# A change to a kernel

A Trainium2 kernel in Tile for eight cores. Each change is traced through the code before it is run; then its result is given, and at the end why.

## The inputs

From the reference program:

~~~python
kernel_name = 'mk_prb_d1_jaxref_r4_f3f054'
_drawn_inputs = setup_float32
def setup_float32(seed: int=0):
    np.random.seed(seed)
    _w = jnp.asarray
    def _L0_attn_setup():
        import jax, jax.numpy as jnp
        import numpy as np
        LN_EPS = 1e-05
        def _phi(x):
            return jax.nn.elu(x) + 1.0
        key = jax.random.key(0)
        ks = jax.random.split(key, 5)
        B, N, D = (4, 2048, 256)
        s = 1.0 / np.sqrt(D)
        return {'H': jax.random.normal(ks[0], (B, N, D), dtype=jnp.float32), 'W_qkv': jax.random.normal(ks[1], (3 * D, D), dtype=jnp.float32) * s, 'b_qkv': jax.random.normal(ks[2], (3 * D,), dtype=jnp.float32) * 0.01, 'W_proj': jax.random.normal(ks[3], (D, D), dtype=jnp.float32) * s, 'b_proj': jax.random.normal(ks[4], (D,), dtype=jnp.float32) * 0.01, 'gamma': jnp.ones((D,), dtype=jnp.float32), 'beta': jnp.zeros((D,), dtype=jnp.float32)}
    _L0_attn_in = _L0_attn_setup()
    def _L0_ffn_setup():
        import jax, jax.numpy as jnp
        import numpy as np
        D_IN, D_HID = (256, 1024)
        def _ternary(key, shape):
            return jax.random.randint(key, shape, -1, 2).astype(jnp.float32)
        def _tlin(x, w, s):
            return jnp.einsum('bsi,oi->bso', x, w) * s
        key = jax.random.key(0)
        ks = jax.random.split(key, 12)
        inv = lambda fan: 1.0 / np.sqrt(fan).astype(np.float32)
        return {'x': jax.random.normal(ks[0], (4, 512, D_IN), dtype=jnp.float32), 'w1_w': _ternary(ks[1], (D_HID, D_IN)), 'w1_s': jax.random.uniform(ks[2], (D_HID,), dtype=jnp.float32) * inv(D_IN), 'w2_w': _ternary(ks[3], (D_HID, D_IN)), 'w2_s': jax.random.uniform(ks[4], (D_HID,), dtype=jnp.float32) * inv(D_IN), 'h1_w': _ternary(ks[5], (D_HID, D_HID)), 'h1_s': jax.random.uniform(ks[6], (D_HID,), dtype=jnp.float32) * inv(D_HID), 'h2_w': _ternary(ks[7], (D_HID, D_HID)), 'h2_s': jax.random.uniform(ks[8], (D_HID,), dtype=jnp.float32) * inv(D_HID), 'w3_w': _ternary(ks[9], (D_IN, D_HID)), 'w3_s': jax.random.uniform(ks[10], (D_IN,), dtype=jnp.float32) * inv(D_HID)}
    _L0_ffn_in = _L0_ffn_setup()
    _d = {'L0_attn_H': _L0_attn_in['H'], 'L0_attn_W_qkv': _L0_attn_in['W_qkv'], 'L0_attn_b_qkv': _L0_attn_in['b_qkv'], 'L0_attn_W_proj': _L0_attn_in['W_proj'], 'L0_attn_b_proj': _L0_attn_in['b_proj'], 'L0_attn_gamma': _L0_attn_in['gamma'], 'L0_attn_beta': _L0_attn_in['beta'], 'L0_ffn_w1_w': _L0_ffn_in['w1_w'], 'L0_ffn_w1_s': _L0_ffn_in['w1_s'], 'L0_ffn_w2_w': _L0_ffn_in['w2_w'], 'L0_ffn_w2_s': _L0_ffn_in['w2_s'], 'L0_ffn_h1_w': _L0_ffn_in['h1_w'], 'L0_ffn_h1_s': _L0_ffn_in['h1_s'], 'L0_ffn_h2_w': _L0_ffn_in['h2_w'], 'L0_ffn_h2_s': _L0_ffn_in['h2_s'], 'L0_ffn_w3_w': _L0_ffn_in['w3_w'], 'L0_ffn_w3_s': _L0_ffn_in['w3_s']}
    _x0 = _d['L0_attn_H']
    _d['L0_attn_H'] = jax.random.normal(jax.random.fold_in(jax.random.key(0), 1), (16, 512, 256), dtype=_x0.dtype)
    del _x0
    return _d
def setup_float32(seed=0):
    import zlib
    import numpy as np
    out = dict(_drawn_inputs(seed))
    spreads = {'L0_attn_gamma': (1.0, 0.2), 'L0_attn_beta': (0.0, 0.1)}
    factors = {}
    for name, (base, spread) in spreads.items():
        noise = np.random.default_rng([zlib.crc32(name.encode()), seed]).standard_normal(out[name].shape)
        drawn = base * np.exp(spread * noise) if base else spread * noise
        out[name] = jnp.asarray(drawn.astype(out[name].dtype))
    for name, factor in factors.items():
        out[name] = (out[name] * factor).astype(out[name].dtype)
    return out
def setup_inputs():
    return {k: jnp.asarray(v).astype(jnp.bfloat16) for k, v in setup_float32(0).items()}
~~~

## The kernel

This version passes the check below.

~~~python
from concourse import bass, mybir, masks
from concourse.replica_groups import get_cc_xor_peer_info
F32 = mybir.dt.float32
BF = mybir.dt.bfloat16
ACT = mybir.ActivationFunctionType
ALU = mybir.AluOpType
ET = mybir.EngineType
def input_shard_spec():
    return {"L0_attn_H": (("core_a", "core_b", "hbm"), None, None)}
def kernel(tc, ins, outs):
    nc = tc.nc
    x, out = ins["L0_attn_H"], outs[0]
    PS = bass.MemoryType.PSUM
    pid = nc.sync.snap(nc.sync.partition_id())
    with (
        tc.tile_pool(name="const", bufs=1) as cp,
        tc.tile_pool(name="wt", bufs=1) as wp,
        tc.tile_pool(name="act", bufs=1) as ap,
        tc.tile_pool(name="work", bufs=2) as wk,
        tc.tile_pool(name="dram", bufs=1, space=bass.MemoryType.DRAM) as dp,
        tc.tile_pool(name="psum", bufs=6, space=PS) as pp,
        tc.tile_pool(name="psum2", bufs=2, space=PS) as pq,
        tc.manual_schedule(engines={ET.Pool, ET.SP, ET.PE, ET.Activation, ET.DVE}),
    ):
        xin = ap.tile([128, 2, 4, 256], BF, name="xin")
        xr = x[:, :, :].rearrange("b (p j) d -> b p j d", j=4)
        nc.sync.dma_start(xin[:, 0, 0:2], xr[0][:, 0:2])
        nc.scalar.dma_start(xin[:, 0, 2:4], xr[0][:, 2:4])
        nc.gpsimd.dma_start(xin[:, 1], xr[1])
        mhalf = cp.tile([128, 4], F32, name="mhalf")
        nc.vector.memset(mhalf[:], -0.5)
        epsc = cp.tile([128, 1], F32, name="epsc")
        nc.vector.memset(epsc[:], 1e-5)
        tbl = cp.tile([128, 2], F32, name="tbl")
        nc.scalar.activation(tbl[:, 0:1], epsc[:], ACT.Sqrt, bias=epsc[:])
        ident = cp.tile([128, 128], BF, name="ident")
        masks.make_identity(nc, ident[:])
        mask = cp.tile([128, 128], BF, name="mask")
        nc.gpsimd.memset(mask[:], 1.0)
        nc.gpsimd.affine_select(out=mask[:], in_=mask[:], compare_op=ALU.is_ge, fill=0.0, base=0,
                                pattern=[[-16, 8], [0, 16]], channel_multiplier=1)
        nc.gpsimd.affine_select(out=mask[:], in_=mask[:], compare_op=ALU.is_ge, fill=0.0, base=15,
                                pattern=[[16, 8], [0, 16]], channel_multiplier=-1)
        mask8 = mask[:].rearrange("p (h v) -> p h v", v=16)[:, :, 0]
        junk = cp.tile([128, 512], BF, name="junk")
        nc.vector.memset(junk[:], 0.0)
        vec = cp.tile([16, 128], BF, name="vec")
        vec2 = cp.tile([18, 128], BF, name="vec2")
        nc.scalar.dma_start(vec[0:8, :], ins["L0_ffn_w1_s"][:].rearrange("(a b) -> a b", b=128))
        nc.scalar.dma_start(vec[8:16, :], ins["L0_ffn_w2_s"][:].rearrange("(a b) -> a b", b=128))
        w12 = wp.tile([128, 2, 2, 1024], BF, name="w12")
        wT = {"w1": w12[:, 0], "w2": w12[:, 1]}
        def loadT(key, name, rows, cols, r0=0, part=None, step=None):
            if key not in wT:
                wT[key] = wp.tile([128, cols // 128, rows], BF, name="wT_" + key)
            lo, hi = part or (0, rows)
            step = step or hi - lo
            for c in range(lo, hi, step):
                nc.sync.dma_start_transpose(wT[key][:, :, c : c + step], ins[name][r0 + c : r0 + c + step, :])
        def bcast(name, lo, hi):
            t = cp.tile([128, hi - lo], BF, name="bc_" + name)
            nc.sync.dma_start(t[:], ins[name][lo:hi].partition_broadcast(128))
            return t
        for part in ((0, 256), (256, 512), (512, 1024)):
            loadT("w1", "L0_ffn_w1_w", 1024, 256, part=part)
            loadT("w2", "L0_ffn_w2_w", 1024, 256, part=part)
        nc.sync.dma_start(vec2[0:8, :], ins["L0_ffn_h1_s"][:].rearrange("(a b) -> a b", b=128))
        nc.sync.dma_start(vec2[8:16, :], ins["L0_ffn_h2_s"][:].rearrange("(a b) -> a b", b=128))
        nc.sync.dma_start(vec2[16:18, :], ins["L0_attn_b_qkv"][0:256].rearrange("(a b) -> a b", b=128))
        bkv = bcast("L0_attn_b_qkv", 256, 768)
        beta = bcast("L0_attn_beta", 0, 256)
        loadT("q", "L0_attn_W_qkv", 256, 256)
        loadT("kv", "L0_attn_W_qkv", 512, 256, r0=256)
        loadT("h1", "L0_ffn_h1_w", 1024, 1024, step=256)
        s3 = bcast("L0_ffn_w3_s", 0, 256)
        bproj = bcast("L0_attn_b_proj", 0, 256)
        gamma = bcast("L0_attn_gamma", 0, 256)
        loadT("p", "L0_attn_W_proj", 256, 256)
        loadT("w3", "L0_ffn_w3_w", 256, 1024, step=128)
        loadT("h2", "L0_ffn_h2_w", 1024, 1024, step=256)
        wps = pp.tile([128, 512], F32, name="mm", tag="mm")
        for _ in range(9):
            nc.tensor.matmul(wps[:], junk[:, 0:128], junk[:], start=True, stop=True)
        xn = ap.tile([128, 2, 4, 256], BF, name="xn")
        xnT = ap.tile([128, 2, 2, 512], BF, name="xnT")
        sc = cp.tile([128, 34], F32, name="sc")
        bq1 = cp.tile([128, 2], F32, name="bq1")
        bk1 = cp.tile([128, 256], F32, name="bk1")
        mone = cp.tile([128, 1], F32, name="mone")
        nc.vector.memset(mone[:], -1.0)
        st = wk.tile([128, 8, 6], F32, name="st", bufs=1)
        mv = wk.tile([128, 8, 2], F32, name="mv", bufs=1)
        rs = wk.tile([128, 8], F32, name="rs", bufs=1)
        sd = wk.tile([128, 4], F32, name="sd", bufs=1)
        base = xn
        def ln_stats(b, js):
            for j in js:
                nc.vector.bn_stats(st[:, b * 4 + j], xin[:, b, j])
            for j in js:
                nc.vector.bn_aggr(mv[:, b * 4 + j], st[:, b * 4 + j])
        def ln_norm(b, j):
            i = b * 4 + j
            nc.vector.tensor_scalar(xn[:, b, j], xin[:, b, j], mv[:, i, 0:1], rs[:, i : i + 1],
                                    ALU.subtract, ALU.mult)
        def ln_tr(pt, b, j):
            for k in range(2):
                nc.tensor.transpose(pt[:, k, j % 2 * 128 : j % 2 * 128 + 128], xn[:, b, j, k * 128 : (k + 1) * 128],
                                    ident[:])
        def base_init(b):
            nc.gpsimd.tensor_tensor(base[:, b], base[:, b], xin[:, b], ALU.add)
            nc.gpsimd.tensor_tensor(base[:, b], base[:, b],
                                    beta[:].unsqueeze(1).to_broadcast([128, 4, 256]), ALU.add)
        for g in range(2):
            ln_stats(0, (2 * g, 2 * g + 1))
            nc.scalar.activation(sd[:, 2 * g : 2 * g + 2], mv[:, 2 * g : 2 * g + 2, 1], ACT.Sqrt, bias=epsc[:])
        pv = pp.tile([128, 512], BF, name="mm", tag="mm")
        for g in range(2):
            pt = pq.tile([128, 2, 256], BF, name="small", tag="small")
            nc.vector.reciprocal(rs[:, 2 * g : 2 * g + 2], sd[:, 2 * g : 2 * g + 2])
            for j in (2 * g, 2 * g + 1):
                ln_norm(0, j)
                ln_tr(pt, 0, j)
            if g == 0:
                nc.scalar.copy(xnT[:, :, 0, 0:256], pt[:])
                nc.tensor.transpose(pv[:, 0:16], vec[:], ident[:16, :16])
            else:
                nc.vector.tensor_copy(xnT[:, :, 0, 256:512], pt[:])
        nc.vector.tensor_copy(sc[:, 0:16], pv[:, 0:16])
        nc.scalar.activation(tbl[:, 1:2], epsc[:], ACT.Silu)
        ln_stats(1, range(4))
        ve1 = wk.tile([128, 4], F32, name="ve1", bufs=1)
        nc.vector.tensor_scalar(ve1[:], mv[:, 4:8, 1], 1e-5, None, ALU.add)
        nc.gpsimd.tensor_tensor(rs[:, 4:8], ve1[:], mhalf[:], ALU.pow)
        base_init(0)
        h = ap.tile([128, 2, 8, 512], BF, name="h")
        g1 = ap.tile([128, 2, 8, 512], BF, name="g1")
        g2 = h
        def in_mm(ps, b, m, lo=0, hi=512):
            for w, p in zip(("w1", "w2"), ps):
                for k in range(2):
                    nc.tensor.matmul(p[:, lo:hi], wT[w][:, k, m * 128 : (m + 1) * 128], xnT[:, k, b, lo:hi],
                                     start=k == 0, stop=k == 1)
        def in_act(ps, b, m):
            s = wk.tile([128, 512], BF, name="silu")
            nc.scalar.activation(s[:], ps[0][:], ACT.Silu, scale=sc[:, m : m + 1])
            nc.vector.scalar_tensor_tensor(h[:, b, m], ps[1][:], sc[:, 8 + m : 9 + m], s[:], ALU.mult, ALU.mult)
        def in_ps():
            return [pp.tile([128, 512], F32, name="mm", tag="mm") for _ in range(2)]
        def ffn_in(b, m):
            ps = in_ps()
            in_mm(ps, b, m)
            in_act(ps, b, m)
        def mid_mm(b, w, src, m, lo=0, hi=512):
            p = pp.tile([128, 512], F32, name="mm", tag="mm")
            for k in range(8):
                nc.tensor.matmul(p[:, 0 : hi - lo], wT[w][:, k, m * 128 : (m + 1) * 128], src[:, b, k, lo:hi],
                                 start=k == 0, stop=k == 7)
            return p
        def mid_act(p, b, dst, so, m, lo=0, hi=512):
            nc.scalar.activation(dst[:, b, m, lo:hi], p[:, 0 : hi - lo], ACT.Gelu, scale=sc[:, so + m : so + m + 1])
        def h1(b, m):
            mid_act(mid_mm(b, "h1", h, m), b, g1, 16, m)
        def h2(b, m, lo=0, hi=512):
            mid_act(mid_mm(b, "h2", g1, m, lo, hi), b, g2, 24, m, lo, hi)
        sums = {}
        def weight_sums(w, eng, mps):
            if w not in sums:
                sums[w] = wp.tile([128, 4, 4, 512], BF, name=f"sums_{w}")
            lo, hi = wT[w][:, 0:4], wT[w][:, 4:8]
            a11, a12, a21, a22 = lo[:, :, 0:512], hi[:, :, 0:512], lo[:, :, 512:1024], hi[:, :, 512:1024]
            s1, s2, s3, s4 = [sums[w][:, i] for i in range(4)]
            c = slice(256 * mps[0], 256 * mps[-1] + 256)
            eng.tensor_tensor(s3[:, :, c], a11[:, :, c], a21[:, :, c], ALU.subtract)
            eng.tensor_tensor(s1[:, :, c], a21[:, :, c], a22[:, :, c], ALU.add)
            eng.tensor_tensor(s2[:, :, c], s1[:, :, c], a11[:, :, c], ALU.subtract)
            eng.tensor_tensor(s4[:, :, c], a12[:, :, c], s2[:, :, c], ALU.subtract)
            return (a11, a12, a22, s1, s2, s3, s4)
        def token_sums(src, b, eng, n=256):
            lo, hi = src[:, b, 0:4], src[:, b, 4:8]
            b11, b12, b21, b22 = lo[:, :, 0:n], lo[:, :, n : 2 * n], hi[:, :, 0:n], hi[:, :, n : 2 * n]
            t1, t2, t3, t4 = [wk.tile([128, 4, 256], BF, name=f"t{i}_st")[:, :, 0:n] for i in range(4)]
            def first():
                eng.tensor_tensor(t3, b22, b12, ALU.subtract)
                eng.tensor_tensor(t1, b12, b11, ALU.subtract)
            def second():
                eng.tensor_tensor(t2, b22, t1, ALU.subtract)
                eng.tensor_tensor(t4, b21, t2, ALU.subtract)
            return (b11, b21, b22, t1, t2, t3, t4), first, second
        def prod(out, wgt, tok, mp, first=True, last=True):
            for i in range(2):
                m = 2 * mp + i
                for k in range(4):
                    nc.tensor.matmul(out[:, i], wgt[:, k, m * 128 : (m + 1) * 128], tok[:, k],
                                     start=first and i == 0 and k == 0, stop=last and k == 3, skip_group_check=True)
        pending = []
        def st_step(b, dst, so, ws, ts, mp, n=256, split=False):
            a11, a12, a22, s1, s2, s3, s4 = ws
            b11, b21, b22, t1, t2, t3, t4 = ts
            u2 = wk.tile([128, 2, 256], F32, name="u2")[:, :, 0:n]
            u3 = wk.tile([128, 2, 256], F32, name="u3")[:, :, 0:n]
            c2 = wk.tile([128, 2, 512], F32, name="c2")[:, :, 0 : 2 * n]
            def bank():
                return pp.tile([128, 2, 256], F32, name="mm", tag="mm")[:, :, 0:n]
            old = []
            def late():
                if old:
                    old.pop(0)()
                    return True
                return False
            def gelu(row, lo, hi, src):
                nc.scalar.activation(dst[:, b, row, lo:hi], src, ACT.Gelu, scale=sc[:, so + row : so + row + 1])
            def p1():
                prod(qa, a11, b11, mp, True, False)
                nc.scalar.copy(u2, qa)
            def p2():
                prod(qa, a12, b21, mp, False, True)
            qa = bank()
            if split:
                yield p1
                yield p2
                yield lambda: [gelu(2 * mp + i, 0, n, qa[:, i]) for i in range(2)]
                old[:], pending[:] = pending, []
            else:
                old[:], pending[:] = pending, []
                p1()
                yield
            if late():
                yield
            qb = bank()
            prod(qb, s3, t3, mp, True, False)
            yield
            if late():
                yield
            qc = bank()
            prod(qc, s2, t2, mp)
            nc.vector.tensor_tensor(u2, u2, qc, ALU.add)
            nc.vector.tensor_tensor(u3, u2, qb, ALU.add)
            yield
            if late():
                yield
            if not split:
                p2()
                for i in range(2):
                    gelu(2 * mp + i, 0, n, qa[:, i])
            qd = []
            def c22():
                qd.append(bank())
                prod(qd[0], s1, t1, mp, True, False)
                nc.vector.tensor_tensor(c2[:, :, n : 2 * n], u3, qd[0], ALU.add)
            def c21():
                prod(qb, a22, t4, mp, False, True)
                nc.vector.tensor_tensor(c2[:, :, 0:n], u2, qb, ALU.add)
                for i in range(2):
                    gelu(2 * mp + i + 4, 0, 2 * n, c2[:, i])
            def c12():
                prod(qd[0], s4, b22, mp, False, True)
                nc.vector.tensor_tensor(u2, u2, qd[0], ALU.add)
                for i in range(2):
                    gelu(2 * mp + i, n, 2 * n, u2[:, i])
            pending[:] = [c22, c21, c12]
            if not split:
                yield
        def st_flush():
            for f in pending:
                f()
                yield
            pending[:] = []
        w3s = wT["w3"]
        outb = base
        def w3_mm(ps, b, j, ks):
            for k in ks:
                nc.tensor.matmul(ps[:, 0:256], g2[:, b, k, j * 128 : (j + 1) * 128], w3s[:, k],
                                 start=k == 0, stop=k == 7)
        def w3_end(ps, b, j):
            nc.vector.tensor_tensor(outb[:, b, j], ps[:, 0:256], base[:, b, j], ALU.add)
        def ffn_out(b, j):
            ps = pq.tile([128, 512], F32, name="small", tag="small")
            w3_mm(ps, b, j, range(8))
            w3_end(ps, b, j)
        qT = ap.tile([128, 2, 2, 512], BF, name="qT")
        kk = ap.tile([128, 2, 4, 256], BF, name="kk")
        vv = ap.tile([128, 2, 4, 2, 129], BF, name="vv")
        att = xin
        scr = dp.tile([2, 512, 256], BF, name="scr")
        late_k = []
        def k_finish():
            while late_k:
                late_k.pop()()
        def attn_in(b, g):
            pk, pq_, pv_ = [pp.tile([128, 512], F32, name="mm", tag="mm") for _ in range(3)]
            kb = wk.tile([128, 2, 256], BF, name="kb")
            ek = wk.tile([128, 2, 256], BF, name="ek")
            eq = wk.tile([128, 512], BF, name="eq")
            for c, p in ((0, pk), (256, pv_)):
                for i in range(2):
                    j = 2 * g + i
                    for k in range(2):
                        nc.tensor.matmul(p[:, i * 256 : i * 256 + 256], xnT[:, k, b, j * 128 : (j + 1) * 128],
                                         wT["kv"][:, k, c : c + 256], start=k == 0, stop=k == 1)
                if c == 0:
                    nc.vector.tensor_tensor(kb[:], p[:].rearrange("p (i f) -> p i f", i=2),
                                            bk1[:].unsqueeze(1).to_broadcast([128, 2, 256]), ALU.add)
                    for k in range(2):
                        nc.tensor.matmul(pq_[:], wT["q"][:, k, g * 128 : (g + 1) * 128], xnT[:, k, b],
                                         start=k == 0, stop=k == 1)
                    nc.scalar.activation(eq[:], pq_[:], ACT.Exp, bias=sc[:, 32 + g : 33 + g])
                else:
                    for i in range(2):
                        nc.scalar.copy(vv[:, b, 2 * g + i, :, 0:128],
                                       p[:, i * 256 : i * 256 + 256].rearrange("p (i v) -> p i v", i=2))
            nc.scalar.activation(ek[:], kb[:], ACT.Exp, bias=mone[:])
            k_finish()
            nc.vector.tensor_scalar(eq[:], eq[:], 1.0, None, ALU.min)
            nc.vector.scalar_tensor_tensor(qT[:, b, g], pq_[:], bq1[:, g : g + 1], eq[:], ALU.add, ALU.max)
            def finish():
                nc.vector.tensor_scalar(ek[:], ek[:], 1.0, None, ALU.min)
                nc.vector.tensor_tensor(kk[:, b, 2 * g : 2 * g + 2], ek[:], kb[:], ALU.max)
            late_k.append(finish)
        def attn_mid(b):
            kvbds, k1ss = [], []
            for i in range(2):
                ps = pq.tile([128, 512], F32, name="small", tag="small")
                for j in range(4):
                    nc.tensor.matmul(ps[:, 0:129], kk[:, b, j, i * 128 : (i + 1) * 128], vv[:, b, j, i],
                                     start=j == 0, stop=j == 3)
                k1 = wk.tile([128, 1], F32, name="k1")
                nc.vector.tensor_copy(k1[:], ps[:, 128:129])
                k1s = wk.tile([128, 8], BF, name="k1s")
                nc.vector.tensor_scalar(k1s[:], mask8, k1[:], None, ALU.mult)
                kvf = wk.tile([128, 128], F32, name="kvf")
                nc.vector.scalar_tensor_tensor(kvf[:], bkv[:, 256 + i * 128 : 384 + i * 128], k1[:], ps[:, 0:128],
                                               ALU.mult, ALU.add)
                kvbd = wk.tile([128, 128], BF, name="kvbd")
                nc.vector.tensor_tensor(kvbd[:], kvf[:], mask[:], ALU.mult)
                kvbds.append(kvbd)
                k1ss.append(k1s)
            yield
            pd = pq.tile([128, 512], F32, name="small", tag="small")
            for i in range(2):
                for j in range(4):
                    nc.tensor.matmul(pd[:, j * 16 + i * 8 : j * 16 + i * 8 + 8], qT[:, b, i, j * 128 : (j + 1) * 128],
                                     k1ss[i][:], start=True, stop=True)
            den = wk.tile([128, 64], F32, name="den")
            nc.vector.tensor_scalar(den[:], pd[:, 0:64], 1e-6, None, ALU.max)
            rec = wk.tile([128, 64], F32, name="rec")
            nc.vector.reciprocal(rec[:], den[:])
            yield
            rv = rec[:].rearrange("p (j i h) -> p j i h", j=4, i=2)
            flat = att[:, b].rearrange("p j d -> p (j d)")
            av = flat.rearrange("p (i h j v) -> p j i h v", i=2, h=8, j=4)
            dst = scr[b].rearrange("(h m) (l v) -> h (m l) v", h=16, v=16).rearrange("h (p j) v -> p h (j v)", p=128)
            av4 = flat.rearrange("p (h f) -> p h f", h=16)
            for i in range(2):
                po = pq.tile([128, 4, 128], F32, name="small", tag="small")
                for j in range(4):
                    nc.tensor.matmul(po[:, j], qT[:, b, i, j * 128 : (j + 1) * 128], kvbds[i][:], start=True, stop=True)
                nc.vector.tensor_tensor(av[:, :, i], po[:].rearrange("p j (h v) -> p j h v", h=8),
                                        rv[:, :, i].unsqueeze(3).to_broadcast([128, 4, 8, 16]), ALU.mult)
                nc.sync.dma_start(dst[:, 8 * i : 8 * i + 8], av4[:, 8 * i : 8 * i + 8])
            nc.sync.dma_start_transpose(xnT[:, :, b], scr[b])
            yield
        def attn_out(b):
            t1 = wk.tile([128, 4, 256], F32, name="t1", bufs=1)
            st = wk.tile([128, 4, 6], F32, name="st2", bufs=1)
            mv = wk.tile([128, 4, 2], F32, name="mv2", bufs=1)
            for g in range(2):
                ps = pq.tile([128, 2, 256], F32, name="small", tag="small")
                for jj in range(2):
                    j = 2 * g + jj
                    for i in range(2):
                        nc.tensor.matmul(ps[:, jj], xnT[:, i, b, j::4], wT["p"][:, i, :],
                                         start=i == 0, stop=i == 1)
                nc.vector.tensor_tensor(t1[:, 2 * g : 2 * g + 2], ps[:],
                                        bproj[:].unsqueeze(1).to_broadcast([128, 2, 256]), ALU.add)
                for j in (2 * g, 2 * g + 1):
                    nc.vector.bn_stats(st[:, j], t1[:, j])
                for j in (2 * g, 2 * g + 1):
                    nc.vector.bn_aggr(mv[:, j], st[:, j])
                if g == 0:
                    yield
            ve = wk.tile([128, 4], F32, name="ve")
            nc.vector.tensor_scalar(ve[:], mv[:, :, 1], 1e-5, None, ALU.add)
            r = wk.tile([128, 4], F32, name="rstd")
            nc.gpsimd.tensor_tensor(r[:], ve[:], mhalf[:], ALU.pow)
            yield
            nb = wk.tile([128, 4], F32, name="nb")
            nc.vector.scalar_tensor_tensor(nb[:], mv[:, :, 0], -1.0, r[:], ALU.mult, ALU.mult)
            t2 = wk.tile([128, 4, 256], BF, name="t2", bufs=1)
            for j in range(4):
                nc.scalar.activation(t2[:, j], t1[:, j], ACT.Identity, scale=r[:, j : j + 1], bias=nb[:, j : j + 1])
            yield
            nc.vector.tensor_tensor(t2[:], t2[:], gamma[:].unsqueeze(1).to_broadcast([128, 4, 256]), ALU.mult)
            nc.gpsimd.tensor_tensor(base[:, b], base[:, b], t2[:], ALU.add)
            yield
        early = [in_ps() for _ in range(2)]
        for lo in (0, 256):
            for m in range(2):
                in_mm(early[m], 0, m, lo, lo + 256)
        for m in range(8):
            if m < 2:
                in_act(early[m], 0, m)
            else:
                ffn_in(0, m)
            if m in (2, 3):
                ln_norm(1, 2 * m - 4)
                ln_norm(1, 2 * m - 3)
            if m in (5, 6):
                pt = pq.tile([128, 2, 256], BF, name="small", tag="small")
                ln_tr(pt, 1, 2 * m - 10)
                ln_tr(pt, 1, 2 * m - 9)
                if m == 5:
                    nc.vector.tensor_copy(xnT[:, :, 1, 0:256], pt[:])
                else:
                    nc.scalar.copy(xnT[:, :, 1, 256:512], pt[:])
        base_init(1)
        nc.vector.memset(vv[:, :, :, :, 128:129], 1.0)
        ts0, f, g = token_sums(h, 0, nc.vector)
        for m in range(8):
            ffn_in(1, m)
            if m in (4, 6):
                (f if m == 4 else g)()
            if m == 3:
                pv2 = pq.tile([128, 512], BF, name="small", tag="small")
                nc.tensor.transpose(pv2[:, 0:18], vec2[:], ident[:18, :18])
                nc.vector.tensor_copy(sc[:, 16:34], pv2[:, 0:18])
                nc.vector.tensor_scalar(bq1[:], sc[:, 32:34], 1.0, None, ALU.add)
                nc.vector.tensor_scalar(bk1[:], bkv[:, 0:256], 1.0, None, ALU.add)
        def step(gen):
            next(gen, None)
        ws1 = weight_sums("h1", nc.gpsimd, [1])
        weight_sums("h1", nc.gpsimd, [0])
        ts1, f1, g1_ = token_sums(h, 1, nc.gpsimd)
        f1()
        g1_()
        ws2 = weight_sums("h2", nc.gpsimd, [0])
        weight_sums("h2", nc.gpsimd, [1])
        nc.gpsimd.tensor_tensor(w3s[:], wT["w3"][:], s3[:].unsqueeze(1).to_broadcast([128, 8, 256]), ALU.mult)
        mid0, mid1 = attn_mid(0), attn_mid(1)
        ao0, ao1 = attn_out(0), attn_out(1)
        sa, sb = [st_step(0, g1, 16, ws1, ts0, mp, split=True) for mp in (1, 0)]
        attn_in(0, 0)
        next(sa)()
        attn_in(0, 1)
        next(sb)()
        next(sa)()
        attn_in(1, 0)
        next(sb)()
        attn_in(1, 1)
        k_finish()
        next(sa)()
        next(sb)()
        ts2, f2, g2_ = token_sums(g1, 0, nc.vector)
        ts3, f3, g3_ = token_sums(g1, 1, nc.vector, 224)
        do = lambda gen: lambda: step(gen)
        nop = lambda: None
        fill = [nop] * 52
        for i, fn in {1: do(mid0), 4: do(mid0), 6: do(mid0), 9: do(mid1), 11: do(mid1), 14: do(mid1), 16: f2,
                      20: g2_, 23: do(ao0), 27: do(ao0), 28: f3, 29: do(ao0), 30: g3_,
                      33: do(ao0), 34: do(ao1), 37: do(ao1), 40: do(ao1), 46: do(ao1)}.items():
            fill[i] = fn
        def run(gen):
            for _ in gen:
                if fill:
                    fill.pop(0)()
        run(sa)
        run(sb)
        for mp in (1, 0):
            run(st_step(1, g1, 16, ws1, ts1, mp))
        for mp in (0, 1):
            run(st_step(0, g2, 24, ws2, ts2, mp))
        pieces = [(0, 0, 4)] + [(1, j, j + 1) for j in range(4)]
        groups = [[(1, 8)]] * 4 + [[(1, 4), (4, 8)]]
        ev2 = ap.tile([128, 14, 256], BF, name="ev2")
        dead0 = sums["h1"][:].rearrange("p s k o -> p (s k o)")
        dead1 = w12[:].rearrange("p w k (o f) -> p (w k o) f", f=256)
        every = [[dead0[:, 0 : 7 * 1024].rearrange("p (r f) -> p r f", r=7)]]
        every += [[dead1[:, 0:7]], [dead1[:, 7:14]], [ev2[:, 0:7]], [ev2[:, 7:10], ev2[:, 10:14]]]
        flat = [e for es in every for e in es]
        orr = out[:, :, :].rearrange("(r b) (p j) d -> b p r j d", b=2, j=4)
        with tc.collective(replica_groups=[list(range(8))], shared_outs=flat, sems=len(flat)) as cc:
            sems = iter(cc.sems)
            sem = [[next(sems) for _ in gs] for gs in groups]
            def send(i, cuts=1):
                b, lo, hi = pieces[i]
                n = (hi - lo) * 256 // cuts
                for arm in tc.SwitchCoreId([ET.Pool], n=512):
                    r = arm.logical % 8
                    for gi, (glo, ghi) in enumerate(groups[i]):
                        e = every[i][gi]
                        if r == 0:
                            cc.wait_entry_barrier(synchronizes=[e])
                            total = 0
                            for q in range(glo, ghi):
                                peer = get_cc_xor_peer_info(arm.logical ^ q, q, node_id_4=arm.node_id_4)
                                total += cuts * bin(peer.peer_dma_mask).count("1")
                            cc.wait_inc(sem[i][gi], total, acquire=[e])
                        elif glo <= r < ghi:
                            peer = get_cc_xor_peer_info(arm.logical, r, node_id_4=arm.node_id_4)
                            src = outb[:, b, lo:hi].rearrange("p j d -> p (j d)")
                            for c in range(0, n * cuts, n):
                                cc.remote_dma(e[:, r - glo, c : c + n], src[:, c : c + n], remote_sem=sem[i][gi],
                                              pid=peer.peer_pid, routing_id=peer.peer_routing_id,
                                              dma_engine_mask=peer.peer_dma_mask)
            def store(i, parts):
                b, lo, hi = pieces[i]
                for gi in parts:
                    if gi < 0:
                        nc.sync.dma_start(orr[b][:, 0, lo:hi], outb[:, b, lo:hi], cond=pid == 0)
                        continue
                    glo, ghi = groups[i][gi]
                    nc.sync.dma_start(orr[b][:, glo:ghi, lo:hi].rearrange("p r j d -> p r (j d)"), every[i][gi],
                                      cond=pid == 0)
            run(st_step(1, g2, 24, ws2, ts3, 0, 224))
            for j in range(4):
                ffn_out(0, j)
            send(0)
            store(0, (-1, 0))
            run(st_step(1, g2, 24, ws2, ts3, 1, 224))
            run(st_flush())
            assert not fill
            h2(1, 0, 448, 512)
            for j in range(3):
                ffn_out(1, j)
                send(j + 1)
                store(j + 1, (-1, 0))
            for m in range(1, 8):
                h2(1, m, 448, 512)
            pa, pb = [pq.tile([128, 512], F32, name="small", tag="small") for _ in range(2)]
            for ps, c, ks in ((pa, 0, range(7)), (pb, 128, range(3)), (pa, 0, (7,)), (pb, 128, range(3, 8))):
                for k in ks:
                    nc.tensor.matmul(ps[:, 0:128], g2[:, 1, k, 384:512], w3s[:, k, c : c + 128],
                                     start=k == 0, stop=k == 7)
                if ks[-1] == 7:
                    nc.vector.tensor_tensor(outb[:, 1, 3, c : c + 128], ps[:, 0:128], base[:, 1, 3, c : c + 128],
                                            ALU.add)
            send(4, 2)
            store(4, (-1, 0, 1))
~~~

## The check

Each version is built for the chip and then run in the instruction-level simulator with its race detector on. The run must end, and the outputs must be finite and agree with the reference within bounds. A version can fail by a data race, a semaphore race, a deadlock, NaN or inf, wrong values, a read of memory that it has not written, or a refusal by the build. The simulator fills memory that was never written with NaN and refuses most reads of bytes that still belong to an earlier tile. Tile gives a tile its slot at its first write; tiles of one tag take their slots in the order in which the code first writes them, while other ready work may be reordered; a deadlock over slots is found when the kernel is built.

## Change 1, to the kernel above

~~~diff
--- before.py
+++ after.py
@@ -260,11 +260,6 @@
             pending[:] = [c22, c21, c12]
             if not split:
                 yield
-        def st_flush():
-            for f in pending:
-                f()
-                yield
-            pending[:] = []
         w3s = wT["w3"]
         outb = base
         def w3_mm(ps, b, j, ks):
@@ -453,7 +448,7 @@
         ts3, f3, g3_ = token_sums(g1, 1, nc.vector, 224)
         do = lambda gen: lambda: step(gen)
         nop = lambda: None
-        fill = [nop] * 52
+        fill = [nop] * 49
         for i, fn in {1: do(mid0), 4: do(mid0), 6: do(mid0), 9: do(mid1), 11: do(mid1), 14: do(mid1), 16: f2,
                       20: g2_, 23: do(ao0), 27: do(ao0), 28: f3, 29: do(ao0), 30: g3_,
                       33: do(ao0), 34: do(ao1), 37: do(ao1), 40: do(ao1), 46: do(ao1)}.items():
@@ -516,14 +511,18 @@
             send(0)
             store(0, (-1, 0))
             run(st_step(1, g2, 24, ws2, ts3, 1, 224))
-            run(st_flush())
             assert not fill
             h2(1, 0, 448, 512)
+            for i in (1, 0, 2):
+                pending[i]()
             for j in range(3):
                 ffn_out(1, j)
                 send(j + 1)
                 store(j + 1, (-1, 0))
-            for m in range(1, 8):
+                if j == 0:
+                    for m in (1, 2):
+                        h2(1, m, 448, 512)
+            for m in range(3, 8):
                 h2(1, m, 448, 512)
             pa, pb = [pq.tile([128, 512], F32, name="small", tag="small") for _ in range(2)]
             for ps, c, ks in ((pa, 0, range(7)), (pb, 128, range(3)), (pa, 0, (7,)), (pb, 128, range(3, 8))):
~~~

### Trace

1. Hunks in order.
 - Hunk 1 deletes the generator `st_flush`, which ran the entries of `pending` in list order with a yield after each.
 - Hunk 2 cuts `fill` from 52 to 49 entries; the dictionary of indices (1 to 46) is untouched.
 - Hunk 3 drops `run(st_flush())`. After `h2(1, 0, 448, 512)` it adds `for i in (1, 0, 2): pending[i]()`. It also moves `h2(1, 1, ...)` and `h2(1, 2, ...)` behind the first `ffn_out(1, 0)`/`send(1)`/`store(1)`, and starts the later loop at 3. Buffers touched include `u2`, `u3`, `c2`, `g2` and PSUM tags `mm` and `small`.

2. Does the fill count still satisfy `assert not fill`? Each yield inside `run` pops one entry.
 - `sa` has given three values by `next`. Under `run` it resumes with `pending` empty, so `late()` is false and only the two yields after `qb` and `qc` remain: 2.
 - `sb` resumes with three old closures: late, qb, late, qc, late gives 5.
 - Each unsplit step gives p1, late, qb, late, qc, late, and the closing yield: 7. There are six of these (two for h1 with b=1, two for h2 with b=0, two with n=224): 42.
 - The total is 2 + 5 + 42 = 49. The former 52 included the three yields of `st_flush`, so 49 empties the list exactly, and index 46 is reached in the last step. The assertion holds.

3. What does `pending` hold when the new loop runs? The line is `pending[:] = [c22, c21, c12]`, executed in the last step, `st_step(1, g2, 24, ws2, ts3, 1, 224)`, so mp=1, n=224, b=1. The older step's closures were moved to `old` and run by its three `late()` calls. Nothing empties `pending` afterwards, so `pending[1]` is `c21`, `pending[0]` is `c22` and `pending[2]` is `c12`. The run order becomes c21, c22, c12, where `st_flush` gave c22, c21, c12.

4. PSUM slots of tag `mm` (6 slots). The last step takes qa, qb, qc. `h2(1, 0)` takes a fourth through `mid_mm`, and `c22` takes qd as a fifth. Of these only qb must stay open across the h2, and qa and qc are drained by instructions already written. Only qb is held across the h2 and first writes follow code order, so no cycle over slots appears. Open groups of two tiles do not share a bank, since two live tiles have separate banks. That is closed by the six slots.

5. Does `c21` still accumulate correctly? `prod(qb, a22, t4, mp, False, True)` adds onto the product `prod(qb, s3, t3, mp, True, False)`. Between them `u3` was formed from qb by `nc.vector.tensor_tensor(u3, u2, qb, ALU.add)`. That read precedes the new matmuls in code and Tile tracks it. The Trainium skill's PSUM page states that a matmul without the first flag adds where the written bit is set, and qb's bits are set by the earlier group. The matmul half of `c21` does not need `c22`.

6. Does the rest of `c21` need `c22`? Its lines are:
 `nc.vector.tensor_tensor(c2[:, :, 0:n], u2, qb, ALU.add)` and then
 `gelu(2 * mp + i + 4, 0, 2 * n, c2[:, i])`.
 With n=224 the add writes columns 0 to 223 of each of the two rows. The gelu reads `c2[:, i]`, where `c2` was sliced `[:, :, 0 : 2 * n]`, so columns 0 to 447. Columns 224 to 447 have one writer: `nc.vector.tensor_tensor(c2[:, :, n : 2 * n], u3, qd[0], ALU.add)`, in `c22`. Under the new order `c22` runs after both gelus.

7. Could those columns have been written earlier under this tile? `c2` is made by `wk.tile([128, 2, 512], F32, name="c2")` anew in every `st_step`. In the step's body only `u2` and `u3` are written; `c2` is touched only in `c22` and `c21`. So the tile's first write is c21's add, and that is when it gets its slot.

 Pool `wk` has bufs=2. There are eight steps, so the eighth `c2` takes the slot the sixth held. That tile was the n=256 step with b=0, mp=1, which wrote columns 0 to 511 of both rows.

 The bytes at columns 224 to 447 therefore hold the sixth tile's data. Tracking can order the read behind a write of this tile only if that write comes earlier in code, and none does. For i=0 the ScalarE read covers 224 stale columns on all 128 partitions; for i=1 the same. Afterwards `c22` is merely ordered after those reads. The read is refused on every schedule.

8. Remaining places. `c12` uses `qd[0]`, which `c22` appends before it, so the index exists. `ffn_out(1, 0)` reads g2 tokens 0 to 127, `ffn_out(1, 1)` 128 to 255 and `ffn_out(1, 2)` 256 to 383, all below 448. Columns 448 to 511, written by the moved `h2` calls, are read only in the final pa/pb block at 384 to 511, after the loop over m=3..7. With m=0 before, 1 and 2 in the first trip, and 3 to 7 after, all eight rows are written. Moving the two calls is harmless.

9. `send(1)` and `store(1)` keep their order relative to `ffn_out(1, 0)`, and no semaphore total changes, because `pieces`, `groups` and the `cuts` arguments are unaltered. No wait was lost with `st_flush`, which held none.

10. Weighing. Counts, slots and semaphores close. The order (1, 0, 2) makes c21's gelu read half of `c2` ahead of its only writer, in a slot that last belonged to another step's tile. This is certain and is met at the gelu itself, before any output could be compared, although the values would also be wrong. The forecast is a refused read of bytes still belonging to an earlier tile.

Verdict before the run: it reads memory that it has not written, or goes out of bounds (chance of passing: 3 in 100).

### Result

The version read memory that it had not written, or went out of bounds.

~~~text
concourse.bass_interp.WorkerFailure: Worker process crashed during simulation: 1 (exit code 1), 2 (exit code 1), 3 (exit code 1), 4 (exit code 1), 5 (exit code 1), 6 (exit code 1), 7 (exit code 1), 8 (exit code 1)
Worker 1 raised RuntimeError: Attempt to read data for sbuf tensor c2_1877 (id: 147) accessed memory that's potentially conflicting with
- c2_1057 (line 201, id: 131)
(The other workers' errors are in this exception's `raised`, and on stderr.)
~~~

## Trying a fix

Steps 6 and 7 found this fault: `c21` runs ahead of `c22`. The message's `c2_1877` is the last step's `c2`, and `c2_1057`, opened on line 201, is the earlier `c2` whose bytes still fill columns 224 to 447. Restoring 0 before 1 suffices.

~~~diff
--- before.py
+++ after.py
@@ -514,5 +514,5 @@
             assert not fill
             h2(1, 0, 448, 512)
-            for i in (1, 0, 2):
+            for i in (0, 1, 2):
                 pending[i]()
             for j in range(3):
~~~

With `c22` first, columns 224 to 447 of `c2` are written before the gelus of `c21` read them, and `qd[0]` exists before `c12`. The `fill` count stays at 49, and `c22` takes the `mm` slot after that of `h2(1, 0, 448, 512)`, which its own gelu frees. All rows of `g2` below token 448 precede `ffn_out(1, 0)`, and the moved `h2` rows precede the pa/pb block. A second hidden fault is the small remaining risk. Chance of passing: 94 in 100.

The patched version passed the check.

The pass confirms that running `c22` before `c21` cures the fault and that no second fault lay behind it in the check; the patched version was not run on a chip. The shared `c2` needs the add of `c22` ahead of the gelus of `c21`. The patch moves whole closures, so the products of `c21`, which do not need `c22`, also come after it, as they did before the change. It gives up only the new order of the two closures. The `fill` count of 49, the closures after `h2(1, 0, 448, 512)` and the moved `h2` calls all stay. No other printed place needs mending.

## Why change 1 failed

The rule is in the check above: most reads of bytes that still belong to an earlier tile are refused. Before the change, the list order of `pending`, which both `late()` and `st_flush` followed, put the writer of the upper half of `c2` ahead of the gelu that reads both halves.

A chip would be harmed too: by the code, the gelu would take the older step's values into `g2` rows 6 and 7, columns 224 to 447.

The trace in hindsight. Steps 6 and 7 decided it. That the older tile in the message is the sixth step's is likely, as the message prints names, ids and a line but no step. Recounted, step 2 holds: 2 + 5 + 6 × 7 = 49, and eight steps make the eighth `c2` follow the sixth.

Step 4 is right that only `qb` must stay open across the `h2`. Its count of five banks is one short: the first `late()` of the last step runs the seventh step's `c22`, which takes a bank of its own, so six `mm` tiles are first written there. Six slots still hold them, and its conclusion stands.

Steps 8 and 9 were not reached by the failing run. The patched version keeps the moved `h2` calls, the sends and the stores, and its pass agrees with both steps.

To carry over. When deferred closures that share a tile are reordered, list for each read its full column range and the closure that writes each part. Any part whose only writer now comes later is read before this tile has written it, and the check refuses most such reads.
